# A change to a kernel

A Trainium2 kernel in raw Bass. Each change is traced through the code before it is run; then its result is given, and at the end why.

## The inputs

From the reference program:

~~~python
kernel_name = 'mk_adj_resnorm_d4_adj_128_c7d676'
~~~

The reference program's inputs, by name, type and shape:

~~~text
x: float32 [2708, 128]
adj: float32 [2708, 2708]
L0_gnn_W: float32 [128, 128]
L0_gnn_a: float32 [256, 1]
L1_gnn_W: float32 [128, 128]
L1_gnn_b: float32 [128]
L2_gnn_W: float32 [128, 128]
L2_gnn_a: float32 [64]
L3_gnn_msg_w: float32 [128, 256]
L3_gnn_msg_b: float32 [128]
L3_gnn_upd_w: float32 [128, 256]
L3_gnn_upd_b: float32 [128]
L3_gnn_ln_w: float32 [128]
L3_gnn_ln_b: float32 [128]
~~~

## The kernel

This version passes the check below. Parts that the changes do not touch are left out, as marked.

~~~python
from contextlib import ExitStack
import concourse.bass as bass
from concourse import mybir
F32 = mybir.dt.float32
BF16 = mybir.dt.bfloat16
I32 = mybir.dt.int32
U32 = mybir.dt.uint32
ALU = mybir.AluOpType
ACT = mybir.ActivationFunctionType
AX = mybir.AxisListType
P = 128
D = 128
HEADS, HD = 4, 32
SLOPE = 0.2
EPS = 1e-5
NEG_INF = 9.0e15
BANK = 512
NB = 22
# ... lines 19 to 25 stand in the diff
AHEAD = 15
LATE = 14
TAIL = 7
TAIL1 = 6
TOP = 7
CAP = 4
EDGE = 2 * 64 + 65
LISTED = EDGE + 128
EW = LISTED + 128
GROUPS2 = [(0, 4), (4, 4), (8, 4), (12, 4), (16, 3), (19, 2), (21, 1)]
QUEUE3 = 6
MSLOTS = 10
SUMS = 7 - CAP
LEAD3 = 3
PAIRS = 11
PAIR, SECOND = 246, 120
OWN = (SECOND, PAIR - SECOND)
KM, KO = 14, 24
O1, O2, O3 = 2 * D + 1, D + HEADS, 3 * D
W3 = D
def wait_apart(eng, always, waits):
    waits = [(s, v if isinstance(v, int) else eng.to_reg(v)) for s, v in waits if not (isinstance(v, int) and v == 0)]
    eng.wait_ge(always, 1)
    for s, v in waits:
        eng.wait_ge(s, v)
class Steps:
    def __init__(self, eng, sem, per_call=0, always=None):
        self.eng, self.sem, self.per_call, self.always = eng, sem, per_call, always
        self.base, self.count = 0, 0
    def call(self, n):
        assert self.count in (0, self.per_call), self.count
        self.base, self.count = n * self.per_call, 0
    def done(self, instruction, apart=False):
        instruction.then_inc(self.sem, 1)
        self.count += 1
        if apart:
            wait_apart(self.eng, self.always, [(self.sem, self.base + self.count)])
        else:
            self.eng.wait_ge(self.sem, self.base + self.count)
def build(nc, x, xT, adj, adjT, w0, w0T, a0, w1T, b1, w2, w2T, a2, wsT, wdT, msg_b, u1T, u2T, upd_b, ln_w, ln_b, out):
    N = x.shape[0]
    LAST = N - P * (NB - 1)
    assert N == PAIR * (PAIRS - 1) + SECOND + P and 0 < LAST < P and SEGS * SEG >= N > (SEGS - 1) * SEG
    def dram(name, shape):
        return nc.dram_tensor(name, shape, F32).ap()
    near0 = dram("near0", (N, D))
    own1 = dram("own1", (N, O1))
    near2, near2f = dram("near2", (N, W2)), dram("near2f", (N, D))
    own2 = dram("own2", (N, O2))
    near3 = dram("near3", (N, W3))
    own3 = dram("own3", (N, O3))
    epem = [dram(f"e{c}", (N, 1)) for c in range(2)]
    sj = [dram(f"sj{c}", (N, 1)) for c in range(HEADS)]
    ctx = ExitStack()
    with ctx:
        def sb(name, shape, dt=F32, life=ctx):
            return life.enter_context(nc.sbuf_tensor(name, shape, dt))
        def sem(name):
            return ctx.enter_context(nc.semaphore(name))
        def flat(buffer, at, n, w):
            return buffer[:, :, :].rearrange("p a b -> p (a b)")[:, at:at + n * w].rearrange("p (n w) -> p n w", w=w)
        def rn(n):
            return P if n < NB - 1 else LAST
        chunks = [(c, min(BANK, N - c)) for c in range(0, N, BANK)]
        CH = len(chunks)
        def blocks_of(c):
            return list(range(4 * c, min(4 * c + 4, NB)))
        def mm(pe, dst, lhsT, rhs, start, stop):
            return pe.matmul(dst, lhsT, rhs, start=start, stop=stop, skip_group_check=True)
        ident, ones = sb("ident", [P, P]), sb("ones", [P, P])
        others, before = sb("others", [P, P]), sb("before", [P, P])
        owned = sb("owned", [P, NB])
        iota = sb("iota", [P, CAP * P])
        places = sb("places", [P, SEGS * 8])
        offs = sb("offs", [P, SEGS * 8])
        ecol = sb("ecol", [P, CAP])
        selz = sb("selz", [P, 4])
        eps = sb("eps", [P, 1])
        w0T_s, w0a, w1T_s = sb("w0T_s", [P, D]), sb("w0a", [P, D + 1]), sb("w1T_s", [P, D])
        w2c = sb("w2c", [P, D + 2 * HEADS])
        a0_s, a2_s = sb("a0_s", [P, 1]), sb("a2_s", [P, 2 * HEADS])
        w3c, u2T_s = sb("w3c", [P, 3 * D]), sb("u2T_s", [P, D])
        b1_b, b3_b = sb("b1_b", [P, D]), sb("b3_b", [P, 2 * D])
        lnw_b, lnb_b = sb("lnw_b", [P, D]), sb("lnb_b", [P, D])
        wa_sum, thr = sb("wa_sum", [P, 1]), sb("thr", [P, 1])
        flag = sb("flag", [P, 1], I32)
        X = sb("X", [P, NB, D])
        hwu = sb("hwu", [P, NB, W2])
        edges = sb("edges", [P, NB, 2 * SEGS * 8])
        lrow = sb("lrow", [P, NB])
        T8, diag = sb("T8", [P, NB, 8]), sb("diag", [P, NB])
        IX = sb("IX", [P, NB, TOP], I32)
        posf = sb("posf", [P, NB, TOP])
        uf = sb("uf", [P, 2, NB])
        u3 = sb("u3", [P, NB, 4], BF16)
        w3 = sb("w3", [P, NB, 32], BF16)
        zd = sb("zd", [P, NB, 2])
        ee = sb("ee", [P, 2, NB])
        emx, gm = sb("emx", [P, 2]), sb("gm", [2, 3])
        gsum = sb("gsum", [P, 2])
        nmx0 = sb("nmx0", [P, 1])
        wts = sb("wts", [P, 3, NB])
        dinv = sb("dinv", [P, 2, NB])
        rz0 = sb("rz0", [P, 2, NB])
        st6 = sb("st6", [P, 4, 6])
        mv = sb("mv", [P, NB, 2])
        std = sb("std", [P, NB])
        rstd = sb("rstd", [P, NB])
        nmr = sb("nmr", [P, NB])
        cnt = sb("cnt", [P, NB])
        negs = sb("negs", [P, NB])
        rowid = sb("rowid", [P, NB])
        wf = sb("wf", [P, 3, NB])
        WIX = sb("WIX", [P, NB], I32)
        rank = sb("rank", [P, 6, NB])
        bad, badv = sb("bad", [P, 8]), sb("badv", [P, 4, NB])
        bads = sb("bads", [P, 1])
        life = ExitStack()
        ring = sb("ring", [P, RING, N], life=life)
        binT = sb("binT", [P, 2, N], BF16, life=life)
        rows = sb("rows", [P, ROWS, N], life=life)
        xT_s = sb("xT_s", [P, NB * D], life=life)
        accT = sb("accT", [P, 2, BANK], life=life)
        tt = sb("tt", [P, 2, 4, D], life=life)
        xcT = sb("xcT", [P, 2, BANK], life=life)
        V64 = sb("V64", [P, 2, SEGS * 8], life=life)
        I64 = sb("I64", [P, 2, SEGS * 8], U32, life=life)
        pos8 = sb("pos8", [P, 2, 8], U32, life=life)
        j64 = sb("j64", [P, SEGS * 8], life=life)
        look = sb("look", [P, TOP, SEGS * 8], life=life)
        found = sb("found", [P, TOP], life=life)
        life.close()
        hw1 = xT_s[:, :].rearrange("p (n d) -> p n d", d=D)
        w2T_s = accT[:, 0, 0:D]
        zsb = xcT
        life = ExitStack()
        pd3 = sb("pd3", [P, NB, D], life=life)
        x3T = sb("x3T", [P, NB, P], life=life)
# ... lines 164 to 169 stand in the diff
        agg = sb("agg", [P, 2, D], life=life)
        msgo, aggS = sb("msgo", [P, 2, CAP, D], life=life), sb("aggS", [P, 2, 2 * P], life=life)
# ... lines 172 to 185 stand in the diff
        u1_b = sb("u1_b", [P, N], life=life)
        junk = sb("junk", [P, N], life=life)
        grows = sb("grows", [P, 4, N], life=life)
        cols = sb("cols", [P, 2, N], life=life)
        G = sb("G", [P, KO, W2], life=life)
        prodg = sb("prodg", [P, KO, D], life=life)
        zero = sb("zero", [1, P + BANK], life=life)
        a0g = sb("a0g", [P, 2], life=life)
        wag, wa1 = sb("wag", [P, 2, P], life=life), sb("wa1", [P, 2], life=life)
        xo = sb("xo", [P, D], life=life)
        Z, rz, gnmx = sb("Z", [P, HEADS], life=life), sb("rz", [P, HEADS], life=life), sb("gnmx", [P, HEADS], life=life)
        zz, ez, ge = sb("zz", [P, 4], life=life), sb("ez", [P, 2], life=life), sb("ge", [P, 2], life=life)
        dpos, dsum = sb("dpos", [P, 1], life=life), sb("dsum", [P, 1], life=life)
        t, t2 = sb("t", [P, D], life=life), sb("t2", [P, D], life=life)
        gst6, gmv, gstd, grstd = (sb("gst6", [P, 6], life=life), sb("gmv", [P, 2], life=life), sb("gstd", [P, 2], life=life),
                                  sb("grstd", [P, 1], life=life))
        xTb, hwm, o1 = sb("xTb", [P, P], life=life), sb("hwm", [P, D], life=life), sb("o1", [P, O1], life=life)
        in2, in3 = sb("in2", [P, O2], life=life), sb("in3", [P, O3], life=life)
        n3t, o3, yt = sb("n3t", [P, W3], life=life), sb("o3", [P, O3], life=life), sb("yt", [P, D], life=life)
        st6g, mvg = sb("st6g", [P, PAIRS, 6], life=life), sb("mvg", [P, NB, 2], life=life)
        stdg, rstdg = sb("stdg", [P, NB], life=life), sb("rstdg", [P, NB], life=life)
        tg, x2T = sb("tg", [P, PAIRS, D], life=life), sb("x2T", [P, PAIRS, D], life=life)
        life.close()
        GP = PAIRS
        own1_all = flat(grows, 0, NB, O1)
        n2t = flat(grows, NB * O1, NB, W2)
        o2t = flat(cols, 0, NB, O2)
        ps = ctx.enter_context(nc.psum_tensor("ps", [P, 8 * BANK], F32))
        def bank(b, at=0, width=BANK):
            return ps[:, b * BANK + at:b * BANK + at + width]
        acc = ps[:, 6 * BANK:6 * BANK + D]
        trn = ps[:, 6 * BANK + D:6 * BANK + 2 * D]
        prj = ps[:, 7 * BANK:8 * BANK]
        list_bank = ps[:, (8 - CAP) * BANK:8 * BANK].rearrange("p (k e) -> p k e", e=BANK)
        threes = [(q, min(3, GP - q)) for q in range(0, GP, 3)]
        def yps(g):
            return ps[:, 3 * g * BANK:3 * g * BANK + GP * D].rearrange("p (q d) -> p q d", d=D)
        def p2ps(c, m):
            at, w = (6 + c % 2) * BANK, D + 2 * HEADS
            return ps[:, at:at + m * w].rearrange("p (q w) -> p q w", w=w)
        s_const = sem("s_const")
        s_near = sem("s_near")
        s_w, s_x, s_w2, s_diag, s_xl = sem("s_w"), sem("s_x"), sem("s_w2"), sem("s_diag"), sem("s_xl")
        s_ring = [sem(f"s_ring{b}") for b in range(RING)]
        s_rows = [sem(f"s_rows{b}") for b in range(ROWS)]
        s_later = [sem(f"s_later{b}") for b in range(ROWS)]
        s_n2, s_n3, s_out = sem("s_n2"), sem("s_n3"), [sem("s_out_a"), sem("s_out_b")]
        s_g = [sem(f"s_g{b}") for b in range(8)]
        s_go = [sem("s_go_a"), sem("s_go_b")]
        k_set = sem("k_set")
        (p_wa, p_hw, p_e, p_ecol, p_gm, p_w2a) = (sem("p_wa"), sem("p_hw"), sem("p_e"), sem("p_ecol"),
                                                              sem("p_gm"), sem("p_w2a"))
        p_l0, p_z, p_sum, p_hw1, p_l1 = sem("p_l0"), sem("p_z"), sem("p_sum"), sem("p_hw1"), sem("p_l1")
        p_tail, p_t, p_xT, p_pr = sem("p_tail"), sem("p_t"), sem("p_xT"), sem("p_pr")
        p_rank, p_list, p_d = sem("p_rank"), sem("p_list"), sem("p_d")
        p_agg, p_opre, p_sums, p_nf = sem("p_agg"), sem("p_opre"), sem("p_sums"), sem("p_nf")
        c_hw, c_sg, c_w, c_hws, c_zs = sem("c_hw"), sem("c_sg"), sem("c_w"), sem("c_hws"), sem("c_zs")
        c_acc, c_std, c_x, c_xT, c_hw1, c_pr = sem("c_acc"), sem("c_std"), sem("c_x"), sem("c_xT"), sem("c_hw1"), sem("c_pr")
        c_neg, c_dinv, c_d = sem("c_neg"), sem("c_dinv"), sem("c_d")
        c_msg, c_msgo, c_aggS, c_h = sem("c_msg"), sem("c_msgo"), sem("c_aggS"), sem("c_h")
        v_few, v_set, v_wa, v_u3, v_w2a, v_e, v_w3 = (sem("v_few"), sem("v_set"), sem("v_wa"), sem("v_u3"), sem("v_w2a"),
                                                      sem("v_e"), sem("v_w3"))
        v_max, v_row, v_pos, v_rs, v_mv, v_nm = sem("v_max"), sem("v_row"), sem("v_pos"), sem("v_rs"), sem("v_mv"), sem("v_nm")
        v_rank, v_M, v_list, v_A, v_win, v_x3 = sem("v_rank"), sem("v_M"), sem("v_list"), sem("v_A"), sem("v_win"), sem("v_x3")
        v_h, v_out, v_s, v_pre, v_agg, v_opre = sem("v_h"), sem("v_out"), sem("v_s"), sem("v_pre"), sem("v_agg"), sem("v_opre")
        o_look, o_ix, o_g = sem("o_look"), sem("o_ix"), sem("o_g")
        s_bad, s_flag = sem("s_bad"), sem("s_flag")
        s_o1a, s_p2c, s_st2, s_st2o, s_yc, s_mvg, s_sg = (sem("s_o1a"), sem("s_p2c"), sem("s_st2"), sem("s_st2o"), sem("s_yc"),
                                                          sem("s_mvg"), sem("s_sg"))
        s_x2T, s_x2, s_x2c, s_p2, s_yT, s_c1 = sem("s_x2T"), sem("s_x2"), sem("s_x2c"), sem("s_p2"), sem("s_yT"), sem("s_c1")
        g_w, g_wa, g_was, g_wac, g_u, g_uc = sem("g_w"), sem("g_wa"), sem("g_was"), sem("g_wac"), sem("g_u"), sem("g_uc")
        g_in = {l: sem(f"g_in_{l}") for l in (1, 0, 2, 3)}
        g_dve = {l: sem(f"g_dve_{l}") for l in (1, 0, 2, 3)}
        g_act = {l: sem(f"g_act_{l}") for l in (0, 2, 3)}
        g_pe = {l: sem(f"g_pe_{l}") for l in (0, 2, 3)}
        g_st = {l: sem(f"g_st_{l}") for l in (1, 0, 2, 3)}
        g_rows = {l: sem(f"g_rows_{l}") for l in (0, 2, 3)}
        g_prod = {l: sem(f"g_prod_{l}") for l in (0, 2, 3)}
        g_acc = {l: sem(f"g_acc_{l}") for l in (0, 2, 3)}
        g_sj, g_sum, g_gelu, g_last = sem("g_sj"), sem("g_sum"), sem("g_gelu"), sem("g_last")
        block = ctx.enter_context(nc.Block())
        def apart(eng, *waits):
# ... lines 268 to 373 left out
        def general_sp(sp):
# ... lines 375 to 381 left out
            def first(n, it, h):
                sp.dma_start(grows[:, 0, 0:N], adj[bass.ds(rows_of(it, h), P), :]).then_inc(g_in[1], 16)
                apart(sp, (g_dve[1], n * 3 + 3))
# ... lines 385 to 393 left out
            def turns(n, l, table, w):
                def one(m, at, K):
                    sp.dma_start(G[:, 0:K, 0:w], table[bass.ds(at, K), :].partition_broadcast(P)).then_inc(g_rows[l], 16)
                    apart(sp, (g_prod[l], m + 1))
                every_turn(sp, n, one)
            def layer0(n, it, h):
# ... lines 400 to 404 left out
                apart(sp, (g_dve[0], step(n, DVE0, "hw")))
                sp.dma_start(*own_rows(n, it, h, own1, o1[:, :])).then_inc(g_st[0], 16)
                apart(sp, (g_pe[0], step(n, PE0, "y")))
# ... lines 408 to 418 left out
            def layer2(n, it, h):
# ... lines 420 to 422 left out
                for c in range(HEADS):
                    sp.dma_start(u1_b[:, :], sj[c].rearrange("n a -> (n a)").partition_broadcast(P)).then_inc(g_sj, 16)
                    apart(sp, (g_dve[2], head_step(n, c, 1)))
                turns(n, 2, near2, W2)
                apart(sp, (g_dve[2], step(n, DVE2, "table")))
# ... lines 428 to 434 left out
            def layer3(n, it, h):
# ... lines 436 to 439 left out
                apart(sp, (g_dve[3], step(n, DVE3, "out")))
# ... lines 441 to 532 left out
        def general_dve(dve):
# ... lines 534 to 635 left out
            def layer3(n, it, h):
                d3.call(n)
                apart(dve, (g_in[3], n * 32 + 32))
# ... lines 639 to 663 left out
        loads_a = [len(range(b, NB, RING)) for b in range(RING)]
        loads_0 = [len(range(b, NB - RING, RING)) for b in range(RING)]
        def in_first(j):
            return 16 * (j // RING + 1)
        def in_layer0(j):
            b = j % RING
            if j >= NB - RING:
                return 16 * loads_a[b]
            return 16 * (loads_a[b] + len(range(j, NB - RING, RING)))
        def in_layer1(j):
            b = j % RING
            return 16 * (loads_a[b] + loads_0[b] + j // RING)
# ... lines 676 to 683 left out
        MAIN1 = NB - TAIL1
# ... lines 685 to 689 left out
        def _(sp):
# ... lines 691 to 694 left out
            def load_ring(j):
                sp.dma_start(ring[0:rn(j), j % RING, :], adjT[j * P:j * P + rn(j), :]).then_inc(s_ring[j % RING], 16)
# ... lines 697 to 700 left out
            for j in range(NB):
                if j >= RING:
                    sp.wait_ge(c_sg, j - RING + 1)
# ... lines 704 to 712 left out
            for p in range(NB - RING):
                sp.wait_ge(p_l0, p + 1)
                sp.wait_ge(c_sg, NB + p + 1)
                load_ring(NB - RING - 1 - p)
            for j in range(RING, NB):
                sp.wait_ge(p_l1, j - RING + 1)
                sp.wait_ge(c_neg, j - RING + 1)
# ... lines 720 to 744 left out
        def _(pool):
# ... lines 746 to 751 left out
            pool.iota(places[:, :], pattern=[[1, SEGS * 8]], base=0, channel_multiplier=0,
                      allow_small_or_imprecise_dtypes=True).then_inc(k_set, 1)
            pool.iota(offs[:, :], pattern=[[SEG, SEGS], [0, 8]], base=0, channel_multiplier=0,
# ... lines 755 to 791 left out
            for n in range(NB):
# ... lines 793 to 804 left out
                lk.done(pool.tensor_tensor(look[0:r, :, :], places[0:r, :].unsqueeze(1).broadcast_to([r, TOP, SEGS * 8]),
                                           posf[0:r, n, :].unsqueeze(2).broadcast_to([r, TOP, SEGS * 8]), ALU.subtract))
                lk.done(pool.tensor_scalar(look[0:r, :, :], look[0:r, :, :], 0.0, None, ALU.is_equal))
                lk.done(pool.tensor_tensor(look[0:r, :, :], look[0:r, :, :],
                                           edges[0:r, n, 0:SEGS * 8].unsqueeze(1).broadcast_to([r, TOP, SEGS * 8]), ALU.mult))
# ... lines 810 to 819 left out
            for g in range(NG3):
# ... lines 821 to 825 left out
                for n in (2 * g, 2 * g + 1):
# ... lines 827 to 830 left out
                    for k in range(TOP):
                        gather(G3[0:rn(n), n % QUEUE3, k, :], near3[:, :], IX[0:rn(n), n, k:k + 1], s_g[n % QUEUE3])
        @block.scalar
        def _(act):
# ... lines 835 to 841 left out
            for j in range(NB):
                act.wait_ge(s_ring[j % RING], in_first(j))
                if j >= 2:
                    act.wait_ge(p_e, j - 1)
                act.activation(binT[0:rn(j), j % 2, :], ring[0:rn(j), j % RING, :], ACT.Sign).then_inc(c_sg, 1)
# ... lines 847 to 857 left out
            def sign0(p):
                j = NB - 1 - p
                act.wait_ge(s_ring[j % RING], in_layer0(j))
                if p >= 2:
                    act.wait_ge(p_z, p - 1)
                act.activation(binT[0:rn(j), p % 2, :], ring[0:rn(j), j % RING, :], ACT.Sign).then_inc(c_sg, 1)
# ... lines 864 to 923 left out
            for j in range(NB):
                if j == LATE:
                    scaled_late()
                act.wait_ge(s_ring[j % RING], in_layer1(j))
                if j >= 2:
                    act.wait_ge(c_neg, j - 1)
                act.activation(binT[0:rn(j), j % 2, :], ring[0:rn(j), j % RING, :], ACT.Relu, scale=-1.0,
                               accum_out=negs[0:rn(j), j:j + 1]).then_inc(c_neg, 1)
# ... lines 932 to 967 left out
            def messages(n):
                act.wait_ge(v_pre, n + 1)
                at = G3[0:rn(n), n % QUEUE3, :, :]
# ... lines 971 to 1004 left out
        def _(pe):
# ... lines 1006 to 1034 left out
            def share0(j, c):
                at, m = chunks[c]
                return mm(pe, ps[:, at:at + m], hwu[0:rn(j), j, 0:D], ring[0:rn(j), j % RING, at:at + m], j == NB - 1, j == 0)
# ... lines 1038 to 1045 left out
            for p in range(MAIN0):
                j = NB - 1 - p
                pe.wait_ge(c_hws, p + 1)
                pe.wait_ge(s_ring[j % RING], in_layer0(j))
# ... lines 1050 to 1057 left out
            def tail0(c):
                for j in range(TAIL - 1, -1, -1):
                    if c == 0:
                        pe.wait_ge(c_hws, NB - j)
                        pe.wait_ge(s_ring[j % RING], in_layer0(j))
# ... lines 1063 to 1081 left out
            def share1(j, c):
                at, m = chunks[c]
                last = mm(pe, ps[:, at:at + m], hw1[0:rn(j), j, :], ring[0:rn(j), j % RING, at:at + m], j == 0, False)
# ... lines 1085 to 1088 left out
            def shares1_until(k):
                pe.wait_ge(c_hw1, k + 1)
                for j in range(min(4 * k + 4, RING - 1)):
# ... lines 1092 to 1095 left out
                    if k == CH - 1:
                        last.then_inc(p_l1, 1)
# ... lines 1098 to 1119 left out
            for j in range(RING - 1, MAIN1):
                pe.wait_ge(s_ring[j % RING], in_layer1(j))
# ... lines 1122 to 1125 left out
                last.then_inc(p_l1, 1)
            def tail1(c):
                for j in range(MAIN1, NB):
                    if c == 0:
                        pe.wait_ge(s_ring[j % RING], in_layer1(j))
# ... lines 1131 to 1152 left out
            def lists(g):
# ... lines 1154 to 1157 left out
                for k in range(CAP):
                    for i in range(2):
                        n = 2 * g + i
                        last = mm(pe, list_bank[:, k, 0:w], M[0:rn(n), n % MSLOTS, k * P:(k + 1) * P], E2[0:rn(n), n, 0:w], i == 0, i == 1)
# ... lines 1162 to 1184 left out
            def own_shares(g):
                if g >= 3:
                    pe.wait_ge(c_h, g - 2)
                if g < NG3 - 1:
                    last = mm(pe, bank(g % 3), ident[:, :], E2[:, 2 * g:2 * g + 2, EDGE:EW], True, True)
                else:
                    for i in range(2):
                        n = 2 * g + i
                        last = mm(pe, bank(g % 3, i * 2 * D, 2 * D)[0:rn(n), :], ident[0:rn(n), 0:rn(n)], E2[0:rn(n), n, EDGE:EW], i == 0, True)
                last.then_inc(p_pr, 1)
            def own_shares_listed():
                for k in range(CAP):
                    for n in range(2):
                        last = mm(pe, bank(3, k * D, D), M[:, n, k * P:(k + 1) * P], E2[:, n, EDGE:LISTED], n == 0, n == 1)
# ... lines 1199 to 1240 left out
        def _(dve):
# ... lines 1242 to 1277 left out
            def places_of(n, s):
                dve.wait_ge(v_max, n * SEGS + s + 1)
# ... lines 1280 to 1291 left out
            def extract_rest(n):
                r = rn(n)
                V, places8 = V64[0:r, n % 2, :], pos8[0:r, n % 2, :]
                places_of(n, SEGS - 1).then_inc(v_row, 1)
                few.done(dve.max(T8[0:r, n, :], V))
                dve.scalar_tensor_tensor(out=j64[0:r, :], in0=V, scalar=0.0, in1=ones[0:r, 0:SEGS * 8], op0=ALU.is_gt, op1=ALU.mult,
# ... lines 1298 to 1300 left out
                few.done(dve.memset(T8[0:r, n, TOP:8], -1.0))
                dve.match_replace(edges[0:r, n, SEGS * 8:2 * SEGS * 8], T8[0:r, n, :], V, 0.0)
                dve.tensor_tensor(edges[0:r, n, 0:SEGS * 8], I64[0:r, n % 2, :], offs[0:r, :], ALU.add)
                dve.tensor_copy(posf[0:r, n, :], places8[:, 0:TOP]).then_inc(v_pos, 1)
            def extract(first, last):
                for piece in range(first, last):
                    n, s = divmod(piece, SEGS + 1)
                    if s < SEGS:
# ... lines 1309 to 1311 left out
            BLOCK = SEGS + 1
# ... lines 1313 to 1320 left out
            quads = bank(0, 0, 4 * NB).rearrange("p (n w) -> p n w", w=4)
            dve.tensor_reduce(zd[:, 0:NB - 1, 0], quads[:, 0:NB - 1, 0:3], AX.X, ALU.add)
            few.done(dve.tensor_reduce(zd[:, NB - 1:NB, 0], quads[:, 0:1, 0:3], AX.X, ALU.add))
            dve.tensor_copy(zd[:, 0:NB - 1, 1], quads[:, 0:NB - 1, 3])
            dve.tensor_copy(zd[0:LAST, NB - 1, 1:2], quads[0:LAST, NB - 1, 3:4])
            few.done(dve.tensor_reduce(zd[0:LAST, NB - 1:NB, 0], quads[0:LAST, NB - 1:NB, 0:3], AX.X, ALU.add))
            few.done(dve.scalar_tensor_tensor(out=ee[:, 0, :], in0=zd[:, :, 0], scalar=SLOPE, in1=zd[:, :, 0], op0=ALU.mult, op1=ALU.max))
            few.done(dve.tensor_scalar(ee[:, 1, :], ee[:, 0, :], -1.0, None, ALU.mult))
            dve.tensor_reduce(emx[:, :], ee[:, :, :], AX.X, ALU.max).then_inc(v_e, 1)
            dve.wait_ge(p_gm, 1)
            dve.tensor_reduce(gm[0:2, 2:3], bank(7, 0, P)[0:2, :], AX.X, ALU.max).then_inc(v_e, 1)
            dve.wait_ge(v_e, 2)
            dve.tensor_scalar(gm[0:2, 0:2], ident[0:2, 0:2], gm[0:2, 2:3], None, ALU.mult).then_inc(v_e, 1)
            dve.wait_ge(p_gm, 2)
            dve.tensor_scalar(nmx0[:, :], bank(7, P, 1), -1.0, None, ALU.mult).then_inc(v_e, 1)
            dve.tensor_copy(gsum[:, :], bank(7, P, 2))
            dve.wait_ge(c_w, 1)
            few.done(dve.tensor_copy(w3[:, :, 0], wts[:, 0, :]))
            few.done(dve.tensor_tensor(wts[:, 1, :], wts[:, 0, :], w3[:, :, 0], ALU.subtract))
            few.done(dve.tensor_copy(w3[:, :, 1], wts[:, 1, :]))
            few.done(dve.tensor_tensor(wts[:, 2, :], wts[:, 1, :], w3[:, :, 1], ALU.subtract))
            dve.tensor_copy(w3[:, :, 2], wts[:, 2, :]).then_inc(v_w3, 1)
            at0 = AHEAD * BLOCK
            extract(FIRST * BLOCK, at0)
            def row_sums(blocks):
                dve.tensor_tensor(dinv[:, 0, blocks], dinv[:, 0, blocks], diag[:, blocks], ALU.add).then_inc(v_rs, 1)
            def row_scales(blocks, k):
                dve.wait_ge(c_dinv, k)
                dve.reciprocal(dinv[:, 1, blocks], dinv[:, 0, blocks]).then_inc(v_rs, 1)
            dve.wait_ge(s_diag, 32)
            dve.wait_ge(v_pos, AHEAD)
            row_sums(slice(0, AHEAD))
            def stats(c):
                for q, n in enumerate(blocks_of(c)):
                    last = dve.bn_stats(st6[0:rn(n), q, :], tt[0:rn(n), c % 2, q, :])
                few.done(last)
                for q, n in enumerate(blocks_of(c)):
                    last = dve.bn_aggr(mv[0:rn(n), n, :], st6[0:rn(n), q, :])
                last.then_inc(v_mv, 1)
            def scales(past, c):
                b = slice(blocks_of(c)[0], blocks_of(c)[-1] + 1)
                dve.wait_ge(c_std, past + c + 1)
                few.done(dve.reciprocal(rstd[:, b], std[:, b]))
                dve.scalar_tensor_tensor(out=nmr[:, b], in0=mv[:, b, 0], scalar=-1.0, in1=rstd[:, b], op0=ALU.mult,
                                         op1=ALU.mult).then_inc(v_nm, 1)
            def after_layer0(c):
                if c == 0:
                    dve.wait_ge(p_sum, 1)
                    few.done(dve.tensor_scalar(rz0[:, 0, :], bank(7, 0, NB), 1e-30, None, ALU.max))
                    few.done(dve.reciprocal(rz0[:, 1, :], rz0[:, 0, :]))
                    dve.wait_ge(s_xl, 32)
                dve.wait_ge(p_t, c + 1)
                if c >= 2:
                    dve.wait_ge(c_x, c - 1)
                for q, n in enumerate(blocks_of(c)):
                    r = rn(n)
                    last = dve.scalar_tensor_tensor(out=tt[0:r, c % 2, q, :], in0=bank(c, q * D, D)[0:r, :], scalar=rz0[0:r, 1, n:n + 1],
                                                    in1=X[0:r, n, :], op0=ALU.mult, op1=ALU.add)
                few.done(last)
                stats(c)
                scales(0, c)
            for c in range(CH):
                after_layer0(c)
                if c == 0:
                    row_scales(slice(0, AHEAD), 1)
                extract(at0 + 3 * c, at0 + 3 * c + 3)
            extract(at0 + 3 * CH, NB * BLOCK)
            dve.wait_ge(v_pos, NB)
            row_sums(slice(AHEAD, NB))
            row_scales(slice(AHEAD, NB), 2)
            def after_layer1(c):
                dve.wait_ge(p_t, CH + c + 1)
                dve.wait_ge(c_x, CH)
                if c >= 2:
                    dve.wait_ge(c_x, CH + c - 1)
                for q, n in enumerate(blocks_of(c)):
                    r = rn(n)
                    last = dve.scalar_tensor_tensor(out=tt[0:r, c % 2, q, :], in0=bank(c, q * D, D)[0:r, :], scalar=dinv[0:r, 1, n:n + 1],
                                                    in1=X[0:r, n, :], op0=ALU.mult, op1=ALU.add)
                few.done(last)
# ... lines 1401 to 1406 stand in the diff
                                           ones[:, 0:1].broadcast_to([P, NB * SEGS * 8]),
                                           more[:, 0, :, :].rearrange("p n k -> p (n k)"), 0.0, ALU.mult, ALU.add))
            few.done(dve.tensor_copy(rank[:, 0, :], more[:, 1, :, SEGS * 8 - 1]))
            dve.tensor_copy(rank[:, 1, 0:1], rank[:, 0, 0:1])
            dve.tensor_tensor(rank[:, 1, 1:NB], rank[:, 0, 1:NB], rank[:, 0, 0:NB - 1], ALU.subtract).then_inc(v_rank, 1)
            dve.wait_ge(s_diag, 32)
            dve.wait_ge(o_ix, NB)
            few.done(dve.tensor_copy(T8[:, :, TOP], diag[:, :]))
            few.done(dve.tensor_copy(wf[:, 0, :], IX[:, :, 0]))
            dve.tensor_tensor(wf[:, 1, :], diag[:, :], T8[:, :, 0], ALU.is_ge)
            few.done(dve.tensor_tensor(wf[:, 2, :], rowid[:, :], wf[:, 0, :], ALU.subtract))
            few.done(dve.tensor_tensor(wf[:, 2, :], wf[:, 2, :], wf[:, 1, :], ALU.mult))
# ... lines 1419 to 1425 stand in the diff
                after_layer1(c)
            dve.wait_ge(p_rank, 1)
            few.done(dve.tensor_copy(rank[:, 4:6, :], bank(7, 0, 2 * NB).rearrange("p (a n) -> p a n", n=NB)))
            dve.tensor_copy(rank[:, 2, 0:NB:2], rank[:, 4, 0:NB:2])
            few.done(dve.tensor_tensor(rank[:, 2, 1:NB:2], rank[:, 4, 1:NB:2], rank[:, 5, 0:NB:2], ALU.add))
            few.done(dve.tensor_tensor(rank[:, 3, :], rank[:, 2, :], rank[:, 1, :], ALU.add))
            few.done(dve.tensor_tensor(badv[:, 3, :], rank[:, 3, :], rank[:, 0, :], ALU.subtract))
            few.done(dve.tensor_tensor(more[:, 1, :, :], more[:, 1, :, :], badv[:, 3, :].unsqueeze(2).broadcast_to([P, NB, SEGS * 8]), ALU.add))
            few.done(dve.tensor_tensor(E2[:, :, 2 * SEGS * 8:3 * SEGS * 8], more[:, 1, :, :], more[:, 0, :, :], ALU.mult))
            def normal2(g, first, count):
                r, b = rn(first), slice(first, first + count)
                dve.wait_ge(s_g[g], 16 * count)
                few.done(dve.tensor_tensor(sum2[0:r, g % 2, 0:count, :], G2[0:r, b, :], X[0:r, b, :], ALU.add))
                for q in range(count):
                    last = dve.bn_stats(st6[0:r, q, :], sum2[0:r, g % 2, q, :])
                few.done(last)
                for q in range(count):
                    last = dve.bn_aggr(mv[0:r, first + q, :], st6[0:r, q, :])
                last.then_inc(v_mv, 1)
                dve.wait_ge(c_std, 2 * CH + g + 1)
                few.done(dve.reciprocal(rstd[:, b], std[:, b]))
                for q in range(count):
                    n = first + q
                    last = dve.tensor_scalar(X[0:r, n, :], sum2[0:r, g % 2, q, :], mv[0:r, n, 0:1], rstd[0:r, n:n + 1], ALU.subtract,
                                             ALU.mult)
                last.then_inc(v_x3, 1)
            def rows_to_list(g):
                for n in (2 * g, 2 * g + 1):
                    few.done(dve.tensor_scalar(Mh[:, n % 2, :], iota[:, :], rank[:, 3, n:n + 1], None, ALU.is_lt))
                    last = dve.scalar_tensor_tensor(out=M[:, n % MSLOTS, :], in0=iota[:, :], scalar=rank[:, 2, n:n + 1], in1=Mh[:, n % 2, :],
                                                    op0=ALU.is_ge, op1=ALU.mult)
                last.then_inc(v_M, 1)
            def take_list(g):
                dve.wait_ge(p_list, g + 1)
                w = SEGS * 8
                here, chosen = Mh[:, 0, 0:CAP * w].rearrange("p (k w) -> p k w", w=w), Mh[:, 1, :].rearrange("p (k i w) -> p k i w", i=2, w=w)
                few.done(dve.tensor_copy(listed[:, :, :], list_bank[:, :, 0:EDGE]))
                if g:
                    dve.tensor_copy(ownL[:, g % 2, :, :], list_bank[:, :, EDGE:LISTED])
                few.done(dve.tensor_tensor(here, listed[:, :, 2 * w:3 * w], ecol[:, :].unsqueeze(2).broadcast_to([P, CAP, w]), ALU.is_equal))
                few.done(dve.tensor_tensor(chosen, listed[:, :, 0:2 * w].rearrange("p k (i w) -> p k i w", w=w),
                                           here.unsqueeze(2).broadcast_to([P, CAP, 2, w]), ALU.mult))
                few.done(dve.tensor_reduce(entry[:, g, :, :], chosen, AX.X, ALU.add))
                few.done(dve.tensor_copy(erow[:, g, :], listed[:, :, 3 * w]))
                dve.tensor_copy(IO[:, g, :], entry[:, g, :, 0]).then_inc(v_list, 1)
            def list_to_rows(g):
                if g:
                    dve.wait_ge(p_sums, g)
                for k in range(CAP):
                    last = dve.tensor_scalar(A[:, k, :], iota[:, 0:2 * P], erow[:, g, k:k + 1], entry[:, g, k, 1:2], ALU.is_equal, ALU.mult)
                last.then_inc(v_A, 1)
            dve.wait_ge(c_pr, CH)
            rows_to_list(0)
            take_list(0)
            for g, (first, count) in enumerate(GROUPS2):
                normal2(g, first, count)
            def normal3(g, signal_at):
                b = slice(2 * g, 2 * g + 2)
                for i in range(2):
                    last = dve.bn_stats(st6[:, i, :], t3[:, i, :])
                few.done(last)
                for i in range(2):
                    last = dve.bn_aggr(mv[:, 2 * g + i, :], st6[:, i, :])
                last.then_inc(v_mv, 1)
                if signal_at == 0:
                    dve.tensor_tensor(xb[:, :, :], X[:, b, :], lnb_b[:, :].unsqueeze(1).broadcast_to([P, 2, D]), ALU.add)
                dve.wait_ge(c_std, 2 * CH + len(GROUPS2) + 2 * g + signal_at + 1)
                few.done(dve.reciprocal(rstd[:, b], std[:, b]))
            def update(g):
                b = slice(2 * g, 2 * g + 2)
                dve.wait_ge(c_h, g + 1)
                dve.tensor_tensor(t3[:, :, :], hh[:, :, :], X[:, b, :], ALU.add).then_inc(v_h, 1)
                dve.wait_ge(v_h, g + 1)
                normal3(g, 0)
                for i in range(2):
                    n = 2 * g + i
                    last = dve.tensor_scalar(t3[:, i, :], t3[:, i, :], mv[:, n, 0:1], rstd[:, n:n + 1], ALU.subtract, ALU.mult)
                few.done(last)
                few.done(dve.tensor_tensor(t3[:, :, :], t3[:, :, :], lnw_b[:, :].unsqueeze(1).broadcast_to([P, 2, D]), ALU.mult))
                few.done(dve.tensor_tensor(t3[:, :, :], t3[:, :, :], xb[:, :, :], ALU.add))
# ... lines 1506 to 1512 left out
            def checks():
                dve.wait_ge(c_neg, NB)
# ... lines 1515 to 1531 left out
            def own_parts(q):
# ... lines 1533 to 1535 left out
                for first, m, r in [(b[0], 4, P)] if q < CH - 1 else [(b[0], 1, P), (b[1], 1, LAST)]:
                    n, to = slice(first, first + m), at + (first - b[0]) * 2 * D
                    last = dve.tensor_tensor(E2[0:r, n, EDGE:EW], ps[0:r, to:to + m * 2 * D].rearrange("p (q w) -> p q w", w=2 * D),
# ... lines 1539 to 1550 left out
            def before_gelu(n):
                r, q = rn(n), n % QUEUE3
                own = bank(n // 2 % 3, n % 2 * 2 * D, D)[0:r, :]
                dve.wait_ge(p_pr, 2 * CH + n // 2 + 1)
                dve.tensor_tensor(G3[0:r, q, TOP, :], pd3[0:r, n, 0:D], own, ALU.add)
                dve.wait_ge(s_g[q], past2[q] + 16 * TOP * (n // QUEUE3 + 1))
                dve.tensor_tensor(G3[0:r, q, 0:TOP, :], G3[0:r, q, 0:TOP, :], own.unsqueeze(1).broadcast_to([r, TOP, D]),
                                  ALU.add).then_inc(v_pre, 1)
            def aggregate(n):
                r, at = rn(n), G3[0:rn(n), n % QUEUE3, :, :]
                dve.wait_ge(c_msg, n + 1)
                few.done(dve.tensor_tensor(at, at, T8[0:r, n, :].unsqueeze(2).broadcast_to([r, TOP + 1, D]), ALU.mult))
# ... lines 1563 to 1603 left out
    D = a["x"].shape[1]
# ... lines 1605 to 1623 left out
~~~

## The check

Each version is built for the chip and then run in the instruction-level simulator with its race detector on. The run must end, and the outputs must be finite and agree with the reference within bounds. A version can fail by a data race, a semaphore race, a deadlock, NaN or inf, wrong values, a read of memory that it has not written, or a refusal by the build. The simulator fills memory that was never written with NaN and refuses most reads of bytes that still belong to an earlier tile.

## Change 1, to the kernel above

~~~diff
--- before.py
+++ after.py
@@ -19,7 +19,7 @@
 SEGS = 8
 SEG = 340
 W2 = D + HEADS
-RING = 8
+RING = 9
 ROWS = 2
 EARLY = 4
 FIRST = 5
@@ -164,6 +164,8 @@
         layer2_life = ExitStack()
         G2 = sb("G2", [P, NB, D], life=layer2_life)
         sum2 = sb("sum2", [P, 2, 4, D], life=layer2_life)
+        sb("apart", [P, 4 * N - 3 * NB * D - 8 * D], life=layer2_life)
+        more = sb("more", [P, 2, NB, SEGS * 8], life=layer2_life)
         layer2_life.close()
         G3 = sb("G3", [P, QUEUE3, TOP + 1, D], life=life)
         Go = sb("Go", [P, 2, CAP, D], life=life)
@@ -172,14 +174,13 @@
         hh, xb = sb("hh", [P, 2, D], life=life), sb("xb", [P, 2, D], life=life)
         t3, yo = sb("t3", [P, 2, D], life=life), sb("yo", [P, 2, 2, D], life=life)
         A = sb("A", [P, CAP, 2 * P], life=life)
-        E2 = sb("E2", [P, NB, EW], life=life)
-        more = sb("more", [P, 2, NB, SEGS * 8], life=life)
         M = sb("M", [P, MSLOTS, CAP * P], life=life)
         Mh = sb("Mh", [P, 2, CAP * P], life=life)
         listed = sb("listed", [P, CAP, EDGE], life=life)
         ownL = sb("ownL", [P, 2, CAP, D], life=life)
         entry, erow = sb("entry", [P, 11, CAP, 2], life=life), sb("erow", [P, 11, CAP], life=life)
         IO = sb("IO", [P, 11, CAP], I32, life=life)
+        E2 = sb("E2", [P, NB, EW], life=life)
         life.close()
         life = ExitStack()
         g_xT = sb("g_xT", [P, N], life=life)
@@ -1401,6 +1402,8 @@
                 stats(c)
                 scales(CH, c)
             dve.wait_ge(v_pos, NB)
+            dve.wait_ge(p_l1, MAIN1)
+            dve.wait_ge(c_neg, MAIN1)
             past8 = edges[:, :, SEGS * 8:2 * SEGS * 8]
             few.done(dve.tensor_scalar(more[:, 0, :, :], past8, 0.0, None, ALU.is_gt))
             few.done(dve.tensor_tensor_scan(more[:, 1, :, :].rearrange("p n k -> p (n k)"),
@@ -1419,7 +1422,6 @@
             few.done(dve.tensor_tensor(wf[:, 0, :], wf[:, 0, :], wf[:, 2, :], ALU.add))
             dve.tensor_copy(WIX[:, :], wf[:, 0, :]).then_inc(v_win, 1)
             dve.wait_ge(c_neg, NB)
-            dve.wait_ge(p_l1, MAIN1)
             dve.tensor_copy(E2[:, :, 0:2 * SEGS * 8], edges[:, :, :])
             few.done(dve.tensor_copy(E2[:, :, EDGE - 1], lrow[:, :]))
             for c in range(CH):
~~~

### Trace

1. The diff, hunk by hunk.
 - `RING` 8 to 9: `ring`, `s_ring`, every `j % RING`, the load counts, `range(RING - 1, MAIN1)`.
 - `apart` and `more` are placed after `sum2` in `layer2_life`.
 - `E2` moves from after `A` to after `IO`; `more` leaves that list.
 - DVE waits `p_l1 >= MAIN1` and `c_neg >= MAIN1` before the first write of `more`.
 - The later `wait_ge(p_l1, MAIN1)` before the `E2` copies goes.

2. Constants: N = 246*10+120+128 = 2708, LAST = 20, MAIN1 = 16, MAIN0 = 22-7 = 15 (by `TAIL`). One ring slot is 10832 B per partition.

3. Does the first phase still fit? Persistent buffers add up to 52556 B (X 11264, hwu 11616, edges 11264, the rest 18412). Phase buffers: ring 97488, binT 10832, rows 21664, xT_s 11264, accT, tt and xcT 12288, V64 and I64 1024, pos8 64, j64 256, look 1792, found 28: 156700. The total is 209256 B. The Trainium skill's SBUF page gives about 208 KiB usable, 212992 B. About 3.7 KB is left, enough for small rounding. Closed.

4. Do the ring counts hold with 9? Layer 0 begins with j=13..21 resident; `range(NB - RING)` loads j=12..0, p=0..12, needing `p_l0` up to 13 of 15. For j=12, slot 3: `loads_a[3]` = 3 (3, 12, 21) and `range(12, 13, 9)` gives one more, 16*4. Layer 1 starts with 0..8 resident; j=9 waits for slot 0's next load and j=21 needs `p_l1 >= 13`, reachable before the tail. `shares1_until` covers 0..7, the main loop 8..15. Closed by `in_layer1` using `j // RING`.

5. Where is `more`? Relative to the phase base: pd3 0, x3T 11264, G2 22528, sum2 33792, apart 37888 with 1360*4 = 5440 B, so `more` is 43328..54592. That is slot 4 and 432 B of slot 5. Their last occupants are j=13 and 14. Tail blocks 16..21 use slots 7, 8, 0, 1, 2, 3. `wait_ge(p_l1, MAIN1)` covers PE reads through 15, `wait_ge(c_neg, MAIN1)` covers the Relu reads through 15. Closed for ring readers.

6. `more` against G3 and later: G3 is 22528..47104, Go to 51200, agg to 52224, msgo to 56320. `more` is last used when column group 128:192 of `E2` is made, before `normal2`. G3's gathers wait in omitted lines, so that pair is not judged.

7. Where is `E2`? aggS ends 58368, hh/xb 60416, t3 61440, yo 63488, A 67584, M 88064, Mh 92160, listed 95248, ownL 99344, entry 99696, erow 99872, IO 100048. `E2` has 22*449*4 = 39512 B: 100048..139560. The old side: binT 97488..108320, rows ..129984, xT_s 129984..141248. So `E2` now lies on binT, rows and most of xT_s. Formerly it was 67584..107096, well short of xT_s.

8. Is anything alive in xT_s? `hw1 = xT_s[...]`, block j at 129984+512j. `share1` reads `hw1[0:rn(j), j, :]`, and `tail1(c)` walks `range(MAIN1, NB)` for each chunk. Block 16 is 138176..138688. `E2[:, 21, :]` starts at 100048+21*1796 = 137764; columns 0:128 reach 138276, giving 100 B inside block 16. Column 192, the `lrow` copy, is at 138532, also in block 16. Rounding each buffer to 32 B moves E2 by 48 and xT_s by 32; both overlaps remain.

9. Is the write ordered after the tail? Before `dve.tensor_copy(E2[:, :, 0:2 * SEGS * 8], edges...)` stand `p_l1 >= 16`, `o_ix >= NB` and `c_neg >= NB`. `p_l1` 16 is met by the share of j=15. `c_neg` 22 needs the last Relu, which needs ring loads allowed at `p_l1` 13. Neither needs any tail matmul. The wait that follows tail results, `dve.wait_ge(p_t, CH + c + 1)` in `after_layer1`, comes after both E2 copies. PE may still read block 16 for chunks 0..5. The engines are independent streams ordered only by semaphores, per the Trainium skill's architecture page. No printed line closes this.

10. The remaining pieces. For binT, `c_neg >= NB` covers every Relu output; `v_pos >= NB` covers extraction, though some `rows` accesses are omitted. Removing the later `p_l1` wait loses nothing, since the same value is awaited earlier on DVE. Neither helps hw1.

11. Weighing: the build should fit and the ring protocol holds. The fault met first is DVE's E2 writes over `hw1` block 16 while `tail1` has unordered reads of it. Wrong sums would follow on some schedules, but the race detector should report the unordered pair first.

Verdict before the run: it fails with a data race (chance of passing: 7 in 100).

### Result

The version failed with a data race.

~~~text
RaceCondition: Single-core race (core 0)
WRITE(E2) without proper synchronization with prior op READ(xT_s) which is PE instruction #991, but this WRITE is only synchronized with PE instructions through #984.
Prior Instruction I-4075 :  PE Matmult out=[dt.float32@ps_set+512:[[4096, 128], [1, 512]]] in=[dt.float32@ring_set+19468:[[24372, 128], [1, 512]], dt.float32@xT_s_set+2048:[[2816, 128], [1, 128]]] start_tensor_calc=False stop_tensor_calc=False tile_size=(128, 128) tile_position=(0, 0) 
Current Instruction I-6294 : DVE TensorCopy wait:S[c_neg]>=22 out=[dt.float32@E2_set:[[9878, 128], [449, 22], [1, 128]]] in=[dt.float32@edges_set:[[2816, 128], [1, 2816]]] 
~~~

## Trying a fix

Steps 8 and 9 found it: `xT_s_set+2048` is `hw1` block 16, and `ring_set+19468` is slot 7, chunk 1. The E2 copies need an order behind every `tail1` read. Moving both below the `after_layer1` loop supplies it through `p_t` at `2 * CH` and keeps the placement.

~~~diff
--- before.py
+++ after.py
@@ -1423,8 +1423,8 @@
             dve.tensor_copy(WIX[:, :], wf[:, 0, :]).then_inc(v_win, 1)
             dve.wait_ge(c_neg, NB)
+            for c in range(CH):
+                after_layer1(c)
             dve.tensor_copy(E2[:, :, 0:2 * SEGS * 8], edges[:, :, :])
             few.done(dve.tensor_copy(E2[:, :, EDGE - 1], lrow[:, :]))
-            for c in range(CH):
-                after_layer1(c)
             dve.wait_ge(p_rank, 1)
             few.done(dve.tensor_copy(rank[:, 4:6, :], bank(7, 0, 2 * NB).rearrange("p (a n) -> p a n", n=NB)))
~~~

The last `after_layer1` waits for the last chunk's transposes, which likely follow all tail matmuls on PE, so the `hw1` reads are finished. The `few` count and the buffer sizes do not change, and the printed list work still comes after the copies. The main risk is a hidden race elsewhere: `G2` now lies over slots whose last blocks are 20 and 21, and the waits of its gathers are left out. A pass is the likelier result. Chance of passing: 77 in 100.

The patched version passed the check.

The run confirms the order in the simulator; the patched version was not run on a chip. The patch cures the race and keeps the nine-slot ring and the new placements. It gives up any overlap of the `E2` copies with the tail. "behind every `tail1` read" is too wide: the reads of `hw1` block 16 are the ones at stake. That `p_t` follows the tail matmuls rested on left-out lines, as the forecast's "likely" says.

## Why change 1 failed

The deciding rule is the Trainium skill's: engines run in parallel, ordered only by semaphores, so bytes are reusable once waits cover their last readers and writers. Before the change `E2` ended at 107096 and `xT_s` began at 119152, behind an eight-slot ring, so the `E2` copies needed no `hw1` read covered; `p_l1` 16 covered PE's reads of the ring slots below. A chip could overwrite block 16 before PE reads it and give wrong sums (not run).

The trace in hindsight. Steps 8 and 9 decided it: the overlap inside block 16, then the lack of any wait covering `tail1`. Recounting gives the same 209256 B total, the same `more` range 43328..54592 and the same rounding shifts of 48 and 32. Step 2 infers MAIN0 from `TAIL`, since its definition is left out. Step 6 leaves G3 against `more` open and step 10 leaves some `rows` accesses open, both for omitted lines. The patched version keeps those placements and passed, so the check found no race in either. The build accepted the nine-slot ring, as step 3 expected. The trace named no second fault, and none showed.

To carry over. When a buffer in reused SBUF is moved, or an earlier one grows and shifts those behind it, add up each new byte range against every earlier buffer and its views. Then check that the waits before the first write cover the last reader and the last writer of those bytes on each engine and in each DMA, including tail loops that run after the awaited count.
